# A change to a kernel

A Trainium2 kernel in raw Bass. Each change is traced through the code before it is run; then its result is given, and at the end why.

## The inputs

From the reference program:

~~~python
kernel_name = 'mk_sandwich_d2_jaxref_r4_0d4db4'
~~~

The reference program's inputs, by name, type and shape:

~~~text
L0_attn_x: float32 [2, 2048, 256]
L0_attn_rms1_w: float32 [256]
L0_attn_rms2_w: float32 [256]
L0_attn_W_in: float32 [1024, 256]
L0_attn_conv_w: float32 [512, 1, 4]
L0_attn_conv_b: float32 [512]
L0_attn_W_xproj: float32 [96, 512]
L0_attn_W_dt: float32 [512, 64]
L0_attn_b_dt: float32 [512]
L0_attn_A_log: float32 [512, 16]
L0_attn_D_skip: float32 [512]
L0_attn_W_out: float32 [256, 512]
L0_attn_W_router: float32 [8, 256]
L0_attn_gate_w: float32 [8, 512, 256]
L0_attn_up_w: float32 [8, 512, 256]
L0_attn_down_w: float32 [8, 256, 512]
L0_ffn_W_r: float32 [256, 256]
L0_ffn_W_k: float32 [256, 256]
L0_ffn_W_v: float32 [256, 256]
L0_ffn_mu_r: float32 [256]
L0_ffn_mu_k: float32 [256]
L1_attn_w_qkv: float32 [768, 256]
L1_attn_b_qkv: float32 [768]
L1_attn_w_o: float32 [256, 256]
L1_attn_b_o: float32 [256]
L1_ffn_ln1_weight: float32 [256]
L1_ffn_ln1_bias: float32 [256]
L1_ffn_ln2_weight: float32 [256]
L1_ffn_ln2_bias: float32 [256]
L1_ffn_qkv_weight: float32 [384, 256]
L1_ffn_proj_weight: float32 [256, 256]
L1_ffn_router_weight: float32 [8, 256]
L1_ffn_moe_w1: float32 [8, 256, 512]
L1_ffn_moe_w2: float32 [8, 512, 256]
~~~

## The kernel

This version passes the check below. Parts that the changes do not touch are left out, as marked.

~~~python
import concourse.bass as bass
from concourse import mybir
from contextlib import ExitStack
fp32 = mybir.dt.float32
bf16 = mybir.dt.bfloat16
i32 = mybir.dt.int32
u32 = mybir.dt.uint32
ALU = mybir.AluOpType
ACT = mybir.ActivationFunctionType
AX = mybir.AxisListType
P = 128
D = 256
DC = D // P
B, L = 2, 2048
TILES = B * L // P
BT = L // P
ED = 512
EC = ED // P
NS = 16
R = 64
KC = 4
T = 512
# ... lines 23 to 26 left out
FC = FF // P
# ... lines 28 to 36 left out
    def __init__(self, eng, sem, base=0, pad=None):
        self.eng, self.sem, self.n, self.base, self.pad = eng, sem, 0, base, pad
# ... lines 39 to 50 left out
    def sb(self, name, shape, dt=fp32):
        return self.ctx.enter_context(self.nc.sbuf_tensor(f"{self.tag}_{name}", shape, dt))
    def ps(self, name, shape, dt=fp32):
        return self.ctx.enter_context(self.nc.psum_tensor(f"{self.tag}_{name}", shape, dt))
    def sem(self, name):
        s = self.nc.alloc_semaphore(name=f"{self.tag}_{name}")
        self.sems.append(s)
        return s
# ... lines 59 to 96 left out
def mamba_phase(nc, io, per):
    H, LG, R2, ident = per.H, per.LG, per.R2, per.ident
    NBUF = 4
    with ExitStack() as ctx:
        m = Mem(nc, ctx, "a", per.sems)
        w_z = m.sb("w_z", [P, DC, ED])
        w_x = m.sb("w_x", [P, KC, DC, ED])
        w_proj = m.sb("w_proj", [P, EC, R + 2 * NS])
        w_dt = m.sb("w_dt", [R, ED])
        w_out = m.sb("w_out", [P, EC, D])
# ... lines 107 to 112 stand in the diff
        a_neg = m.sb("a_neg", [P, EC, NS])
        diag_d = m.sb("diag_d", [P, EC, P])
        halfneg = m.sb("halfneg", [P, TJ, 2])
        mv = m.sb("mv", [P, TJ, 2])
        st = m.sb("st", [P, TJ, 6])
        pad = m.sb("pad", [P, 8])
        pv = m.sb("pv", [P, TJ, 2])
        neg = m.sb("neg", [P, TJ])
# ... lines 121 to 129 left out
        hT = m.sb("hT", [P, DC, KC - 1 + T])
        halo = [m.sb(f"halo{s}", [P, DC, KC - 1]) for s in range(2)]
        xc = [m.sb(f"xc{s}", [P, EC, T]) for s in range(2)]
        z = [m.sb(f"z{s}", [P, EC, T]) for s in range(2)]
        delta = [m.sb(f"delta{s}", [P, EC, T]) for s in range(2)]
        u = [m.sb(f"u{s}", [P, EC, T]) for s in range(2)]
        b_bc = m.sb("b_bc", [P, NBUF, T])
        c_tok = [m.sb(f"c_tok{s}", [P, TJ, NS]) for s in range(2)]
        hs = [m.sb(f"hs{k}", [P, EC, T]) for k in range(NBUF)]
        carry = m.sb("carry", [P, 2, EC, NS])
        acc = [m.sb(f"acc{s}", [P, TJ, ED]) for s in range(2)]
        part = m.sb("part", [P, 2, TJ // 2, ED])
        w_m = hs[0][:, 0:DC, :]
# ... lines 143 to 145 left out
        fx = m.ps("fx", [P, T])
        fy = m.ps("fy", [P, T])
        s_w = m.sem("weights")
        s_wm = m.sem("conv_weights")
        s_wx = m.sem("tap_weights")
# ... lines 151 to 163 left out
        s_hn = m.sem("hn")
        s_xn = m.sem("layer_norm")
        s_halo = m.sem("halo")
        s_full = {"X": m.sem("x_task_full"), "Y": m.sem("y_task_full")}
        s_free = {"X": m.sem("x_task_free"), "Y": m.sem("y_task_free")}
        s_zc = m.sem("z_silu")
        s_xc = m.sem("xc")
# ... lines 171 to 176 stand in the diff
        s_ln = m.sem("ln")
        s_delta = m.sem("delta")
        s_u = m.sem("u")
        s_da = m.sem("dA")
        s_dbx = m.sem("dBx")
        s_scan = m.sem("scan")
        s_turn = m.sem("h_transposed")
# ... lines 184 to 195 left out
        EARLY = {2: ["f1"], 3: ["xc0.1"], 4: ["xc0.3"], 5: ["xc1.0"], 6: ["xc1.3"], 7: ["xc2.2"], 8: ["xc3.1"],
                 10: ["dt.2", "dt.3"], 11: ["d2", "d3"], 13: ["z0"], 14: ["z3"], 15: ["r"]}
        LATE = {1: ["y0", "f0"], 2: ["y1", "xc0.0"], 3: ["y2", "xc0.2"], 4: ["y3"], 5: ["xc1.1", "xc1.2"], 6: ["xc2.0", "xc2.1"],
                7: ["xc2.3", "xc3.0"], 8: ["xc3.2", "xc3.3"], 9: ["dt.0", "dt.1"], 10: ["d0", "d1"], 11: ["ct"], 12: ["o1"], 13: ["z1", "z2"],
                14: ["g0", "g1"]}
        BETWEEN = {12: ["o0"]}
        MID_ACT = {1: ["norms"], 2: ["f1"], 10: ["dt"], 11: ["d2", "d3"], 13: ["z0"], 14: ["x1", "z2", "z3"]}
        END_ACT = {0: ["moments"], 1: ["f0"], 4: ["xc0"], 5: ["own"], 6: ["xc1"], 7: ["xc2"], 8: ["silus"], 10: ["d0", "d1"],
                   11: ["exp", "round", "ct"], 12: ["ln"], 13: ["z1"], 14: ["g0", "g1"], 15: ["rows"]}
        LEAD, SHORT = 2, ()
# ... lines 206 to 212 stand in the diff
            return [t.split(".")[0] for t in names if side(t) == b and ("." not in t or t.endswith(".0"))]
        SEQ = {b: [t for n in range(NS) for t in first_parts(EARLY.get(n, []) + BETWEEN.get(n, []) + LATE.get(n, []), b)] for b in "XY"}
        FSEQ = {b: [t for t in FRONT if side(t) == b] for b in "XY"}
        OFF = (1, 3)
        ON = tuple(j for j in range(TJ) if j not in OFF)
        ND, NO, ADDS = len(ON), len(OFF), NS - 1
        def count(name, U):
            b = side(name)
            if U is None:
                return FSEQ[b].index(name) + 1
            return lin(U, len(SEQ[b]), len(FSEQ[b]) + SEQ[b].index(name) + 1)
        def h2T_of(s):
            return acc[s][:, 0:DC, :]
        def loaded(U, n):
            return lin(U, 16 * (NS // NBUF), 16 * (n // NBUF + 1))
        def turned(U, n, j):
            return lin(U, NS * TJ, TJ * n + j + 1 + TURNED)
        def summed_count(U, n, j):
            return lin(U, NS * ND, ND * n + ON.index(j) + 1 + ND)
        def part_count(U, n, j):
            return lin(U, NS * NO, NO * n + OFF.index(j) + 1 + NO)
# ... lines 234 to 240 stand in the diff
        def unit(i, hf):
            return (2, hf, i)
        def after(U):
            return (U[0], U[1] + 1, U[2])
        def before(U):
            return (U[0], U[1] - 1, U[2])
        block = ctx.enter_context(nc.Block())
        @block.sync
        def _(sp):
            xv = io["L0_attn_x"].rearrange("b (j p) d -> p (b j) d", p=P)
# ... lines 251 to 257 stand in the diff
            for t0, t1 in ((BT, BT + TJ), (TJ, BT), (BT + TJ, TILES)):
                sp.dma_start(H[:, t0:t1, :], xv[:, t0:t1, :]).then_inc(s_xr, 16)
            rv = io["norm_rows"].rearrange("(t p) d -> p t d", p=P)
            sp.sem_inc(s_rst, 16)
            def store_b(s, q):
                rows = slice(q * NS // 2, (q + 1) * NS // 2)
                sp.dma_start(io["b_rows"][s, rows, :], dbc[R + q * NS // 2:R + (q + 1) * NS // 2, :]).then_inc(s_bst, 16)
            def load_b(n, s):
                sp.dma_start(b_bc[:, n % NBUF, :], io["b_rows"][s, n:n + 1, :].broadcast_to([P, T])).then_inc(s_bl[n % NBUF], 16)
            sp.wait_ge(s_free["Y"], FSEQ["Y"].index("dt") + 1)
# ... lines 268 to 272 left out
            with sp.Fori(0, NB) as i:
                for hf in range(2):
                    U = unit(i, hf)
                    F = after(U)
                    for n in range(NS):
                        if n == NS - NBUF:
                            sp.wait_ge(s_free["Y"], count("dt", U))
                            store_b(1 - hf, 0)
                        sp.wait_ge(s_dbx, lin(U, 2 * NS, 2 * n + 2))
# ... lines 282 to 289 left out
            for k in range(NBUF):
                sp.wait_ge(s_bl[k], 16 * (2 * NB * (NS // NBUF) + 1))
# ... lines 292 to 295 left out
        def _(pool):
# ... lines 297 to 299 left out
            pool.memset(acc[1][:], 0.0).then_inc(s_const, 1)
            pool.memset(xc[1][:], 0.0).then_inc(s_prep, 1)
            pool.memset(part[:], 0.0).then_inc(s_const, 1)
            pool.wait_ge(s_const, 4)
            pool.sem_inc(s_prep, 1)
            def front_power(F, s):
# ... lines 306 to 308 left out
                pool.tensor_tensor(nb[s][:], pw[s][:], neg[:].unsqueeze(2).broadcast_to([P, TJ, 2]), ALU.mult).then_inc(s_pw, 1)
            def front_u(F, s, q):
                half = slice(2 * q, 2 * q + 2)
                pool.wait_ge(s_delta, lin(F, 2, q + 1))
                pool.tensor_tensor(u[s][:, half, :], delta[s][:, half, :], xc[s][:, half, :], ALU.mult).then_inc(s_u, 1)
# ... lines 314 to 322 left out
            def product(U, n, q, s):
                k, width = n % NBUF, 1 if n in SHORT else 2
                for c in range(2 * q, 2 * q + 2, width):
                    w = slice(c, c + width)
                    last = pool.tensor_tensor(hs[k][:, w, :], u[s][:, w, :], b_bc[:, k:k + 1, :].broadcast_to([P, width, T]), ALU.mult)
                last.then_inc(s_dbx, 1)
            def add(U, n, s):
                if n == 1:
                    return
                pool.wait_ge(s_part, part_count(U, n, OFF[-1]))
                pool.wait_ge(s_add, added_count(U, n, 1))
                pool.sem_inc(s_go, 1)
                pool.dma_start(acc[s][:, OFF[0]:TJ:2, :], part[:, n % 2], accum_op=ALU.add).then_inc(s_add, 16)
            F0 = (0, 0, None)
            front_power(F0, 0)
            for k in range(2):
# ... lines 339 to 350 stand in the diff
                    product(F0, n, q, 0)
            with pool.Fori(0, NB) as i:
                for hf in range(2):
                    U = unit(i, hf)
                    F = after(U)
                    tile0 = i * TJ + (BT - TJ if hf == 0 else 0)
                    for n in range(NS):
                        ahead = n + LEAD
                        if ahead == NS:
                            pool.wait_ge(s_u, lin(F, 2, 2))
                        pool.wait_ge(s_turn, lin(U, NS * TJ, TJ * (ahead - 2) + TURNED))
                        pool.wait_ge(s_carry, lin(U, NS, ahead - 2 + KEPT))
                        pool.wait_ge(s_bl[ahead % NBUF], loaded(U, ahead))
                        if n == 13:
                            pool.wait_ge(s_sub, lin(F, 2, 2))
# ... lines 366 to 375 left out
                        if n == 13:
                            pool.wait_ge(s_xc, lin(F, 1, 1))
                            pool.wait_ge(s_free[side("xc3")], count("xc3", U))
# ... lines 379 to 387 left out
        def _(act):
            link = Link(act, s_a)
            def moments(F):
# ... lines 391 to 393 left out
                act.activation(pv[:, :, 1], mv[:, :, 1], ACT.Copy, scale=1.0 + EPS_RMS, bias=EPS_LN * EPS_RMS).then_inc(s_pv, 1)
# ... lines 395 to 404 left out
            def evac(name, U, F, s, silu=False):
                b = side(name)
                ps = fx if b == "X" else fy
                done = s_free[b]
                act.wait_ge(s_full[b], count(name, U))
                k = int(name[-1]) if name[-1].isdigit() else 0
                if name in ("f0", "f1"):
                    act.activation(hT[:, k, KC - 1:], ps[:], ACT.Copy, scale=rms1[:, k:k + 1]).then_inc(done, 1)
                    if name == "f1":
                        act.wait_ge(s_free[side("f0")], count("f0", U))
                        act.wait_ge(s_free[side("f1")], count("f1", U))
                        act.activation(hT[:, :, 0:KC - 1], halo[s][:], ACT.Copy).then_inc(s_halo, 1)
                        act.wait_ge(s_halo, lin(F, 2, 1))
                        act.activation(halo[s][:], hT[:, :, T:], ACT.Copy).then_inc(s_halo, 1)
                elif name[:2] == "xc":
                    if silu:
                        act.activation(xc[s][:, k, :], ps[:], ACT.Silu, bias=conv_b[:, k:k + 1]).then_inc(done, 1)
                    else:
                        act.activation(xc[s][:, k, :], ps[:], ACT.Copy).then_inc(done, 1)
                elif name[0] == "z":
                    act.activation(z[s][:, k, :], ps[:], ACT.Copy).then_inc(done, 1)
                elif name == "dt":
                    if U is not None:
                        act.wait_ge(s_bst, lin(U, 32, 32))
                    act.activation(dbc[:], ps[0:R + 2 * NS, :], ACT.Copy).then_inc(done, 1)
                elif name[0] == "d":
                    act.activation(u[s][:, k, :], ps[:], ACT.Abs, bias=b_dt[:, k:k + 1]).then_inc(s_sp, 1)
                    act.activation(delta[s][:, k, :], ps[:], ACT.Relu, bias=b_dt[:, k:k + 1]).then_inc(done, 1)
                elif name == "ct":
                    act.activation(c_tok[s][:], ps[:, 0:TJ * ROWS].rearrange("p (a n) -> p a n", n=ROWS)[:, :, R + NS:],
                                   ACT.Copy).then_inc(done, 1)
                elif name in ("g0", "g1"):
                    act.activation(h2T_of(s)[:, k, :], ps[:], ACT.Copy, scale=per.rms2[:, k:k + 1]).then_inc(done, 1)
            def copy_x1(tile0):
                for j in range(TJ):
                    last = act.activation(x1[:, j, :], H[:, bass.ds(tile0 + j, 1), :].rearrange("p a d -> p (a d)"), ACT.Copy)
                last.then_inc(s_h1, 1)
            def norm_rows(tile0):
                for j in range(TJ):
                    last = act.activation(x1[:, j, :], H[:, bass.ds(tile0 + j, 1), :].rearrange("p a d -> p (a d)"), ACT.Copy,
                                          scale=R2[:, bass.ds(tile0 + j, 1)])
                last.then_inc(s_rows, 1)
            def gates(U, s):
                for name in ("z2", "z3"):
                    act.wait_ge(s_free[side(name)], count(name, before(U)))
                act.activation(z[s][:], z[s][:], ACT.Silu).then_inc(s_zc, 1)
            def silus(U, F, s):
                for c in range(EC - 1):
                    act.wait_ge(s_free[side(f"xc{c}")], count(f"xc{c}", U))
# ... lines 454 to 459 stand in the diff
            def softplus_round(F, s):
                act.wait_ge(s_sp, lin(F, EC + 1, EC + 1))
                act.activation(acc[s][:].rearrange("p a b -> p (a b)"), u[s][:].rearrange("p a b -> p (a b)"), ACT.Copy,
                               bias=1.0).then_inc(s_q, 1)
            def softplus_ln(F, s):
                act.wait_ge(s_fix, lin(F, 2, 2))
                act.activation(u[s][:], u[s][:], ACT.Ln, bias=1.0).then_inc(s_ln, 1)
            def factor(U, n, c, s):
                k = n % NS
                act.wait_ge(s_scan, lin(U, NS * EC, (n - 1) * EC + c + 1 + SCANNED))
                act.activation(dA[c][:], delta[s][:, c, :], ACT.Exp, scale=a_neg[:, c, k:k + 1]).then_inc(s_da, 1)
            def weighted(U, n, j, s):
# ... lines 472 to 475 left out
                if n == 1:
                    act.wait_ge(s_free[side("ct")], count("ct", before(U)))
# ... lines 478 to 482 left out
                act.activation(to, hT_ps[j % 2][:], ACT.Copy, scale=c_tok[s][:, j, k:k + 1]).then_inc(s_part, 1)
            F0 = (0, 0, None)
            moments(F0)
            act.wait_ge(s_pw, 1)
            norms(0, 0)
            act.wait_ge(s_w, N_WEIGHTS)
            act.wait_ge(s_prep, N_PREP - 1 - EC)
            act.sem_inc(s_zc, 1)
            act.sem_inc(s_part, NO)
            for name in FRONT:
                if name == "xc0":
                    link(act.activation(a_neg[:], a_log[:], ACT.Exp))
# ... lines 495 to 512 stand in the diff
            with act.Fori(0, NB) as i:
                for hf in range(2):
                    U = unit(i, hf)
                    F = after(U)
                    tile0 = i * TJ + (BT - TJ if hf == 0 else 0)
                    def task(name):
                        if name == "exp":
                            softplus_exp(F, 1 - hf)
                        elif name == "round":
                            softplus_round(F, 1 - hf)
                        elif name == "ln":
                            softplus_ln(F, 1 - hf)
                        elif name == "x1":
                            copy_x1(tile0)
                        elif name == "moments":
# ... lines 528 to 540 left out
                    for n in range(NS):
                        here = hf if n else 1 - hf
                        there = hf if n + 1 < NS else 1 - hf
                        if n == NS - 1:
                            act.wait_ge(s_delta, lin(F, 2, 2))
# ... lines 546 to 550 left out
                        if n == 14:
                            for o in ("o0", "o1"):
                                act.wait_ge(s_free[side(o)], count(o, U))
                        act.activation(carry[:, here, :, (n - 1) % NS], hs[(n - 1) % NBUF][:, :, T - 1],
                                       ACT.Copy).then_inc(s_carry, 1)
# ... lines 556 to 573 left out
            act.wait_ge(s_free["Y"], len(FSEQ["Y"]) + 2 * NB * len(SEQ["Y"]) + 2)
            act.wait_ge(s_rst, 16 * (2 * NB + 1))
            copy_x1(TILES - TJ)
            for name in ("g0", "g1"):
                k = int(name[-1])
                act.wait_ge(s_full["Y"], len(FSEQ["Y"]) + 2 * NB * len(SEQ["Y"]) + 3 + k)
                act.activation(h2T_of(1)[:, k, :], fy[:], ACT.Copy, scale=per.rms2[:, k:k + 1]).then_inc(s_free["Y"], 1)
# ... lines 581 to 583 left out
        def _(dve):
            dve.memset(hs[NBUF - 1][:], 0.0).then_inc(s_prep, 1)
# ... lines 586 to 593 left out
            def flat(t, q):
                return t[:].rearrange("p a b -> p (a b)")[:, q * 2 * T:(q + 1) * 2 * T]
            def softplus_fix(F, s):
                dve.wait_ge(s_q, lin(F, 1, 1))
                for q in range(2):
                    dve.scalar_tensor_tensor(out=flat(acc[s], q), in0=flat(acc[s], q), scalar=-1.0, in1=flat(u[s], q),
                                             op0=ALU.add, op1=ALU.subtract).then_inc(s_fix, 1)
            def softplus_sub(F, s):
                for q in range(2):
                    dve.wait_ge(s_fix, lin(F, 2, q + 1))
                    dve.tensor_tensor(flat(delta[s], q), flat(delta[s], q), flat(acc[s], q), ALU.subtract).then_inc(s_sub, 1)
            def softplus_add(F, s):
                dve.wait_ge(s_ln, lin(F, 1, 1))
                for q in range(2):
                    dve.wait_ge(s_sub, lin(F, 2, q + 1))
                    dve.tensor_tensor(flat(delta[s], q), flat(delta[s], q), flat(u[s], q), ALU.add).then_inc(s_delta, 1)
            def gated(U, c, s):
                b = side(f"y{c}")
                dve.wait_ge(s_full[b], count(f"y{c}", U))
                if c == 0:
                    dve.wait_ge(s_zc, lin(U, 1, 1))
                dve.tensor_tensor(z[s][:, c, :], (fx if b == "X" else fy)[:], z[s][:, c, :], ALU.mult).then_inc(s_free[b], 1)
# ... lines 616 to 631 left out
            def summed(U, n, j, s):
# ... lines 633 to 637 left out
                if k == 0:
                    if j == 0:
                        dve.wait_ge(s_free[side("ct")], count("ct", before(U)))
                    dve.tensor_scalar(acc[s][:, j, :], hT_ps[j % 2][:], weight, None, ALU.mult).then_inc(s_acc, 1)
                    return
                dve.wait_ge(s_acc, lin(U, NS * ND, ND * (n - 1) + ON.index(j) + 1 + ND))
                dve.scalar_tensor_tensor(out=acc[s][:, j, :], in0=hT_ps[j % 2][:], scalar=weight,
                                         in1=acc[s][:, j, :], op0=ALU.mult, op1=ALU.add).then_inc(s_acc, 1)
            F0 = (0, 0, None)
            dve.wait_ge(s_x, 16)
            stats(0)
            dve.wait_ge(s_wm, 32)
            for k in range(KC):
                last = dve.tensor_tensor(w_x[:, k, :, :], w_m, taps[:, k:k + 1, :].broadcast_to([P, DC, ED]), ALU.mult)
            last.then_inc(s_wx, 1)
            dve.memset(c_tok[1][:], 0.0).then_inc(s_prep, 1)
            for s in range(2):
                dve.memset(halo[s][:], 0.0).then_inc(s_prep, 1)
# ... lines 656 to 664 stand in the diff
            pre = link.n
            with dve.Fori(0, NB) as i:
                link = Link(dve, s_d, i * PER_D + pre, pad)
                for hf in range(2):
                    U = unit(i, hf)
                    F = after(U)
                    tile0 = i * TJ + (BT - TJ if hf == 0 else 0)
                    for n in range(NS):
                        k = n % NBUF
                        here = hf if n else 1 - hf
                        def scan(c):
                            if c % 2 == 0:
                                dve.wait_ge(s_dbx, lin(U, 2 * NS, 2 * n + c // 2 + 1))
                            dve.wait_ge(s_da, lin(U, NS * EC, n * EC + c + 1))
                            dve.tensor_tensor_scan(hs[k][:, c, :], dA[c][:], hs[k][:, c, :],
# ... lines 680 to 689 left out
                        if n == 13:
                            dve.wait_ge(s_full["X"], count("o1", U))
                            residual(1, fx, tile0).then_inc(s_free["X"], 1)
                        if n == 14:
                            dve.wait_ge(s_free["X"], count("o1", U))
# ... lines 695 to 701 left out
                        if n == 12:
                            softplus_fix(F, 1 - hf)
                            softplus_sub(F, 1 - hf)
                            dve.wait_ge(s_full["Y"], count("o0", U))
                            dve.wait_ge(s_xn, lin(U, 1, 1))
                            residual(0, fy, tile0).then_inc(s_free["Y"], 1)
                        if n == 15:
                            dve.wait_ge(s_full["Y"], count("r", U))
                            dve.wait_ge(s_rr, lin(U, 1, 1))
                            logits(fy, tile0).then_inc(s_free["Y"], 1)
# ... lines 712 to 720 left out
            for half in range(2):
                dve.wait_ge(s_full["Y"], y_end + 1 + half)
                residual(half, fy, t_end).then_inc(s_free["Y"], 1)
            dve.wait_ge(s_free["Y"], y_end + 2)
            link = Link(dve, s_d, NB * PER_D + pre, pad)
            rms_stats(t_end, 2 * NB + 1)
            dve.wait_ge(s_full["Y"], y_end + 5)
            dve.wait_ge(s_rr, 2 * NB + 1)
            logits(fy, t_end).then_inc(s_free["Y"], 1)
        @block.tensor
        def _(pe):
            pe.sem_inc(s_turn, TURNED)
            def output(ps, c, s):
                pe.matmul(ps[:], diag_d[:, c, :], xc[s][:, c, :], start=True, stop=False)
                for j in range(TJ):
                    last = pe.matmul(ps[:, j * P:(j + 1) * P], acc[s][:, j, c * P:(c + 1) * P], ident[:],
                                     start=False, stop=j == TJ - 1)
                return last
            def run(name, U, F, s, ps, part_=None):
                k = int(name[-1]) if name[-1].isdigit() else 0
                if name in ("f0", "f1"):
# ... lines 742 to 747 stand in the diff
                            last = pe.matmul(ps[:], w_x[:, q, d, k * P:(k + 1) * P], hT[:, d, q:q + T],
                                             start=q == 0 and d == 0, stop=q == KC - 1 and d == DC - 1)
                elif name[0] == "z":
                    for d in range(DC):
                        last = pe.matmul(ps[:], w_z[:, d, k * P:(k + 1) * P], hT[:, d, KC - 1:], start=d == 0, stop=d == DC - 1)
                elif name == "dt":
                    pe.wait_ge(s_xc, lin(F, 1, 1))
                    for c in range(EC) if part_ is None else (part_,):
                        last = pe.matmul(ps[0:R + 2 * NS, :], w_proj[:, c, :], xc[s][:, c, :], start=c == 0, stop=c == EC - 1)
                elif name == "ct":
                    for j in range(TJ):
                        last = pe.transpose(ps[:, j * ROWS:(j + 1) * ROWS], dbc[:, j * P:(j + 1) * P], ident[0:ROWS, 0:ROWS])
                elif name[0] == "d":
                    last = pe.matmul(ps[:], w_dt[:, k * P:(k + 1) * P], dbc[0:R, :], start=True, stop=True)
# ... lines 762 to 777 left out
            def task(name, U, F, s):
                whole, _, part_ = name.partition(".")
                b = side(name)
                if part_ in ("", "0"):
                    if not (U is None and count(whole, U) == 1):
                        pe.wait_ge(s_free[b], count(whole, U) + -1)
                    if whole == "xc0":
                        pe.wait_ge(s_halo, lin(F, 2, 2))
                    if whole in ("d0", "ct"):
                        pe.wait_ge(s_free[side("dt")], count("dt", U))
# ... lines 788 to 790 left out
                    if whole == "o0":
                        pe.wait_ge(s_free[side("y3")], count("y3", U))
                    if whole == "g0":
                        pe.wait_ge(s_h1, lin(U, 1, 1))
                    if whole == "r":
                        for g in ("g0", "g1"):
                            pe.wait_ge(s_free[side(g)], count(g, U))
                last = run(whole, U, F, s, fx if b == "X" else fy, int(part_) if part_ else None)
                if part_ in ("", str(KC - 1)):
                    last.then_inc(s_full[b], 1)
            def turn(U, n, j):
                q, m_ = (j - 2, n) if j >= 2 else (j + 2, n - 1)
                if q in ON:
                    pe.wait_ge(s_acc, lin(U, NS * ND, ND * m_ + ON.index(q) + 1 + ND))
                else:
                    pe.wait_ge(s_part, lin(U, NS * NO, NO * m_ + OFF.index(q) + 1 + NO))
                if j == 0:
                    pe.wait_ge(s_scan, lin(U, NS * EC, n * EC + SCANNED))
                for c in range(EC):
                    last = pe.transpose(hT_ps[j % 2][:, c * P:(c + 1) * P], hs[(n - 1) % NBUF][:, c, j * P:(j + 1) * P], ident[:])
# ... lines 811 to 820 stand in the diff
                    F = after(U)
                    for n in range(NS):
                        turn(U, n, 0)
                        turn(U, n, 1)
                        for name in EARLY.get(n, []):
                            task(name, U, F, 1 - hf)
                        turn(U, n, 2)
                        for name in BETWEEN.get(n, []):
# ... lines 829 to 837 left out
            pe.wait_ge(s_da, 2 * NB * NS * EC + EC)
            for c in range(EC):
                output(dA[c], c, 1).then_inc(s_yl, 1)
            pe.wait_ge(s_yg, EC)
            y_end = len(FSEQ["Y"]) + 2 * NB * len(SEQ["Y"])
            for q, name in enumerate(("o0", "o1", "g0", "g1", "r")):
                pe.wait_ge(s_free["Y"], y_end + q)
                if name == "g0":
                    pe.wait_ge(s_h1, 2 * NB + 1)
                run(name, None, F0, 1, fy).then_inc(s_full["Y"], 1)
def routing_phase(nc, io, per, tag, load_weights):
# ... lines 849 to 853 left out
    with ExitStack() as ctx:
# ... lines 855 to 864 left out
        before = m.sb("before", [P, P], bf16)
# ... lines 866 to 929 left out
        def _(act):
            act.wait_ge(s_mx, 1)
            act.activation(prob[:], prob[:], ACT.Exp).then_inc(s_e, 1)
            act.wait_ge(s_c, 9)
            for q in range(CH):
# ... lines 935 to 940 left out
                act.activation(marks[:, t, 0, :], in_col[:, t, :], ACT.Copy, scale=part[:, 0:1]).then_inc(s_lane, 1)
                act.wait_ge(s_off, q + 1)
                act.activation(in_row[:, q * PT:q * PT + BY_ACT, :], off_row[q % 2][:], ACT.Relu, scale=-1.0, bias=1.0).then_inc(s_row, 1)
        @block.vector
        def _(dve):
# ... lines 946 to 949 left out
            dve.tensor_tensor(prob[:], LG[:], wide(mx[:]), ALU.subtract).then_inc(s_mx, 1)
# ... lines 951 to 989 left out
            for q in range(CH):
                t = slice(q * PT, (q + 1) * PT)
                dve.tensor_tensor(in_col[:, t, :], lanes[:, 0:NP].unsqueeze(1).broadcast_to([P, PT, NP]),
                                  col[:, t].unsqueeze(2).broadcast_to([P, PT, NP]), ALU.is_equal).then_inc(s_col, 1)
# ... lines 994 to 1014 left out
        def _(pe):
            pe.wait_ge(s_c, 9)
            pe.wait_ge(s_pick, 1)
            flat = picks[:].rearrange("p a e -> p (a e)")
            pe.matmul(rank_ps[:], before[:], flat, start=True, stop=True)
            pe.matmul(total_ps[:], ones[:], flat, start=True, stop=True).then_inc(s_rank, 1)
# ... lines 1021 to 1027 left out
def moe_phase(nc, io, per, tag, w_up, w_gate, w_down, scale, shift):
    NSTEP = STEPS
    NX, LAG = 4, 6
    with ExitStack() as ctx:
# ... lines 1032 to 1037 left out
        hT = [m.sb(f"hT{k}", [P, FC, P]) for k in range(2)]
# ... lines 1039 to 1049 left out
        s_hT = m.sem("hT")
# ... lines 1051 to 1092 left out
        def _(act):
            def head(s, k, n):
                act.wait_ge(s_up, at(s, 1))
                if w_gate is not None:
                    if n is None or n >= 2:
                        act.wait_ge(s_hT, at(s, -1))
                    act.activation(gs[k][:], g_ps[k][:], ACT.Silu).then_inc(s_gs, 1)
                else:
                    if n is None or n >= 2:
                        act.wait_ge(s_y, at(s, -1))
                    act.activation(hT[k][:], u_ps[k][:], ACT.Gelu_apprx_tanh).then_inc(s_hT, 1)
            def gate_copy(s, k):
                e = act.value_load(per.plan[0:1, bass.ds(at(s), 1)], min_val=0, max_val=E - 1)
                act.activation(wg[k][:], w_gate[:, :, bass.ds(e * FF, FF)], ACT.Copy).then_inc(s_wg, 1)
# ... lines 1107 to 1115 left out
        def _(dve):
# ... lines 1117 to 1131 left out
            def body(s, k, n):
                x_in(s, k, n)
                if n != 0:
                    p, kp, np_ = (s[0], s[1] - 1, s[2]), 1 - k, None if n is None else n - 1
                    if w_gate is not None:
# ... lines 1137 to 1139 left out
                        dve.tensor_tensor(hT[kp][:], gs[kp][:], u_ps[kp][:], ALU.mult).then_inc(s_hT, 1)
# ... lines 1141 to 1143 left out
            if w_gate is not None:
# ... lines 1145 to 1147 left out
                dve.tensor_tensor(hT[kp][:], gs[kp][:], u_ps[kp][:], ALU.mult).then_inc(s_hT, 1)
# ... lines 1149 to 1188 left out
class Residual:
# ... lines 1190 to 1198 left out
        self.half = m.sb("r_neghalf", [P, TJ])
# ... lines 1200 to 1214 left out
        link(last, padded=True)
# ... lines 1216 to 1220 left out
    def constants(self, pool):
        pool.memset(self.half[:], -0.5).then_inc(self.s_half, 1)
        pool.wait_ge(self.s_half, 1)
    def inverse(self, pool, U, s):
        pool.wait_ge(self.s_mv, lin(U, 1, 1))
        pool.tensor_tensor(self.rs[s][:], self.v[s][:], self.half[:], ALU.pow).then_inc(self.s_pow, 1)
        pool.wait_ge(self.s_pow, lin(U, 1, 1))
        pool.tensor_tensor(self.nb[s][:], self.rs[s][:], self.neg[s][:], ALU.mult).then_inc(self.s_rs, 1)
    def scale(self, act, U, s):
        act.wait_ge(self.s_rs, lin(U, 1, 1))
        for j in range(TJ):
            last = act.activation(self.r[s][:, j, :], self.r[s][:, j, :], ACT.Identity,
                                  scale=self.rs[s][:, j:j + 1], bias=self.nb[s][:, j:j + 1])
        last.then_inc(self.s_sc, 1)
    def add(self, dve, link, U, s, t0, old=None):
# ... lines 1236 to 1245 left out
        link(last, padded=True)
        for j in range(TJ):
            last = dve.bn_aggr(self.agg2[:, j, :], self.st2[:, j, :])
        link(last, padded=True)
        dve.tensor_copy(self.per.MV[:, bass.ds(t0, TJ), :], self.agg2[:])
        last = dve.tensor_scalar(self.v2[s][:, 0, :], self.agg2[:, :, 1], EPS_LN, None, ALU.add)
# ... lines 1252 to 1259 left out
def combine_phase(nc, io, per, tag, x, x_in=None, store=None):
    NBUF = 3
# ... lines 1262 to 1335 left out
def mix_phase(nc, io, per, x, x_in, G):
# ... lines 1337 to 1339 left out
    NBUF = 3
    with ExitStack() as ctx:
# ... lines 1342 to 1344 left out
        half = m.sb("neghalf", [P, TJ])
# ... lines 1346 to 1367 left out
        s_w = m.sem("weights")
# ... lines 1369 to 1402 left out
        def flat(t):
            return t.rearrange("p a d -> p (a d)")
        @block.sync
        def _(sp):
            for t, n in ((w_r, "w_r"), (w_k, "w_k"), (w_v, "w_v"), (mu, "mu")):
                sp.dma_start(t[:], io[n]).then_inc(s_w, 16)
# ... lines 1409 to 1474 left out
        def _(act):
# ... lines 1476 to 1479 left out
            def scale(k, u, r):
# ... lines 1481 to 1591 left out
        def _(pe):
# ... lines 1593 to 1598 left out
            pe.wait_ge(s_w, 64)
# ... lines 1600 to 1637 left out
def attention_matrix_phase(nc, io, per, G):
    with ExitStack() as ctx:
# ... lines 1640 to 1655 left out
        s_w = m.sem("weights")
        s_c = m.sem("const")
        s_pe = m.sem("product")
# ... lines 1659 to 1663 left out
        def _(sp):
            for t, n in ((w_kT, "att_w_kT"), (w_vT, "att_w_vT"), (w_q, "att_w_q"), (w_oT, "att_w_oT"),
                         (b_rows, "att_b_rows"), (b_q, "att_b_q")):
                sp.dma_start(t[:], io[n]).then_inc(s_w, 16)
            sp.wait_ge(s_w, N_W)
# ... lines 1669 to 1673 left out
        def _(dve):
# ... lines 1675 to 1690 left out
            dve.wait_ge(s_w, N_W)
# ... lines 1692 to 1701 left out
        def _(pe):
            pe.wait_ge(s_w, N_W)
            def product(b, lhsT, rhs, extra=None):
                for o in range(DC):
                    for c in range(DC):
                        last = pe.matmul(q_ps[b][:, o, :], lhsT[:, c, o * P:(o + 1) * P], rhs[:, c, :],
                                         start=c == 0, stop=c == DC - 1 and extra is None)
                    if extra is not None:
                        last = extra(b, o)
                return last
# ... lines 1712 to 1738 left out
def attend_phase(nc, io, per, x):
# ... lines 1740 to 1745 left out
    with ExitStack() as ctx:
        m = Mem(nc, ctx, "p", per.sems)
        w_qkv = m.sb("w_qkv", [P, DC, D + 2 * KV])
        w_proj = m.sb("w_proj", [P, DC, D])
# ... lines 1750 to 1753 left out
        half = m.sb("neghalf", [P, 2 * Q])
# ... lines 1755 to 1789 left out
        s_w = m.sem("weights")
# ... lines 1791 to 1807 left out
        s_q = m.sem("qkv_psum")
# ... lines 1809 to 1832 left out
        def _(sp):
            for t, n in ((w_qkv, "w_qkv"), (w_proj, "w_proj"), (ln_w, "ln1_w"), (ln_b, "ln1_b"), (w_router, "w_router1"),
                         (per.ln2_w, "ln2_w"), (per.ln2_b, "ln2_b")):
                sp.dma_start(t[:], io[n]).then_inc(s_w, 16)
            sp.wait_ge(s_w, 16 * 7)
# ... lines 1838 to 1846 left out
        def _(pool):
            pool.memset(ones[:], 1.0).then_inc(s_c, 1)
            pool.memset(half[:], -0.5).then_inc(s_c, 1)
# ... lines 1850 to 1855 left out
            for n in range(N + LATE_R):
# ... lines 1857 to 1862 left out
                if has(n) and not has(n - LATE_P - 1):
                    s = n % 2
                    pool.wait_ge(s_mv, n + 1)
                    pool.tensor_tensor(r_rs[s][:], r_v[s][:], half[:], ALU.pow).then_inc(s_pow, 1)
# ... lines 1867 to 1873 left out
                if has(n) and has(n - LATE_P - 1):
                    s = n % 2
                    pool.wait_ge(s_mv, n + 1)
                    pool.tensor_tensor(r_rs[s][:], r_v[s][:], half[:], ALU.pow).then_inc(s_pow, 1)
# ... lines 1878 to 1884 left out
        def _(act):
# ... lines 1886 to 1893 left out
            def copy_applied(U, b):
                act.wait_ge(s_l, B * U + b + 1)
                act.activation(halves(r[U % 2][:])[:, b, :], l_ps[:].rearrange("p k d -> p (k d)"), ACT.Copy).then_inc(s_lc, 1)
            act.wait_ge(s_row, 1)
            for b in range(B):
                act.activation(row[b][:], o_ps[b][:], ACT.Copy).then_inc(s_rowc, 1)
            copy_turned("l", 0, aT[0])
            act.wait_ge(s_w, 16 * 7)
            for n in range(N + LATE_R):
# ... lines 1903 to 1911 left out
                if has(n - 1):
                    act.wait_ge(s_rs, n)
                    s = (n - 1) % 2
                    for q in range(2 * Q):
                        last = act.activation(r[s][:, q, :], r[s][:, q, :], ACT.Identity, scale=r_rs[s][:, q:q + 1],
                                              bias=r_nb[s][:, q:q + 1])
                    last.then_inc(s_sc, 1)
                if has(p):
                    if p >= 1:
                        act.wait_ge(s_q, Q * p)
# ... lines 1922 to 1924 left out
                if has(p):
                    if p >= 2:
                        act.wait_ge(s_att, p - 1)
                    for q in range(Q):
                        act.wait_ge(s_q, Q * p + q + 1)
                        act.activation(qkv[p % 2][:, q, :], q_ps[q][:], ACT.Copy).then_inc(s_qc, 1)
# ... lines 1931 to 1945 left out
                if has(p):
                    act.wait_ge(s_sh, p + 1)
                    act.activation(ex[:], sh[:], ACT.Exp, scale=float(HD) ** -0.5).then_inc(s_ex, 1)
        @block.vector
        def _(dve):
# ... lines 1951 to 2000 left out
            for n in range(N + LATE_R):
# ... lines 2002 to 2063 left out
                if has(p):
                    dve.wait_ge(s_d, c_mx)
                    dve.tensor_tensor(sh[:], sc[:], mx[:].unsqueeze(1).broadcast_to(wide), ALU.subtract).then_inc(s_sh, 1)
# ... lines 2067 to 2084 left out
        def _(pe):
# ... lines 2086 to 2111 left out
            pe.wait_ge(s_w, 16 * 7)
            for n in range(N + LATE_R):
# ... lines 2114 to 2125 left out
                if has(p):
                    copied("p", p)
                    for q in range(Q):
# ... lines 2129 to 2136 left out
                        last.then_inc(s_q, 1)
# ... lines 2138 to 2165 left out
def _layout(inputs):
    import numpy as np
    g = {k: np.asarray(v) for k, v in inputs.items()}
    def kmaj(w):
        k, n = w.shape
        return np.ascontiguousarray(w.reshape(k // 128, 128, n).transpose(1, 0, 2))
    def feat(v):
        return np.ascontiguousarray(v.reshape(-1, 128).T)
    o = {"L0_attn_x": g["L0_attn_x"]}
# ... lines 2175 to 2180 stand in the diff
    o["w_proj0"] = kmaj(xp)
    o["w_dt"] = np.ascontiguousarray(g["L0_attn_W_dt"].T)
    o["b_dt"], o["d_skip"] = feat(g["L0_attn_b_dt"]), feat(g["L0_attn_D_skip"])
    o["w_out"] = kmaj(g["L0_attn_W_out"].T)
    o["w_router0"] = kmaj(g["L0_attn_W_router"].T)
    def experts(w):
        e, k, n = w.shape
# ... lines 2188 to 2191 left out
    for n in "rkv":
        o[f"w_{n}"] = kmaj(g[f"L0_ffn_W_{n}"].T)
# ... lines 2194 to 2219 left out
def program(nc, io):
    with ExitStack() as ctx:
# ... lines 2222 to 2227 left out
        X = late.sb("residual", [P, TILES, D])
# ... lines 2229 to 2255 left out
~~~

## The check

Each version is built for the chip and then run in the instruction-level simulator with its race detector on. The run must end, and the outputs must be finite and agree with the reference within bounds. A version can fail by a data race, a semaphore race, a deadlock, NaN or inf, wrong values, a read of memory that it has not written, or a refusal by the build. The simulator fills memory that was never written with NaN and refuses most reads of bytes that still belong to an earlier tile.

## Change 1, to the kernel above

~~~diff
--- before.py
+++ after.py
@@ -107,6 +107,7 @@
         w_router = m.sb("w_router", [P, DC, E])
         rms1 = m.sb("rms1", [P, DC])
         conv_b = m.sb("conv_b", [P, EC])
+        conv_t = m.sb("conv_t", [P, EC, KC])
         b_dt = m.sb("b_dt", [P, EC])
         d_skip = m.sb("d_skip", [P, EC])
         a_log = m.sb("a_log", [P, EC, NS])
@@ -171,6 +172,9 @@
         s_bst = m.sem("b_rows_stored")
         s_bl = [m.sem(f"b_loaded{k}") for k in range(NBUF)]
         s_sp = m.sem("softplus_parts")
+        s_first = m.sem("first_softplus_half")
+        s_silu = m.sem("first_silu")
+        s_first_u = m.sem("first_products")
         s_q = m.sem("softplus_rounded")
         s_fix = m.sem("softplus_fix")
         s_sub = m.sem("softplus_fixed")
@@ -206,7 +210,7 @@
         NEXT_ACT = {3: ["gates"]}
         LONG_END = (8, 10, 11)
         ON_X = ("f0", "f1", "xc0", "xc1", "xc3", "d0", "d2", "ct", "o1", "z1", "z3", "g1")
-        FRONT = ["f0", "f1", "xc0", "xc1", "xc2", "xc3", "dt", "d0", "d1", "d2", "d3", "ct", "z0", "z1", "z2", "z3"]
+        FRONT = ["f0", "f1", "xc0", "xc2", "xc1", "xc3", "dt", "d0", "d1", "d2", "d3", "ct", "z0", "z1", "z2", "z3"]
         def side(name):
             return "X" if name.split(".")[0] in ON_X else "Y"
         def first_parts(names, b):
@@ -234,7 +238,7 @@
         def added_count(U, n, back=0):
             return lin(U, 16 * ADDS, 16 * ((n - 1 if n > 1 else 0) + 3 - back))
         ROWS = R + 2 * NS
-        N_WEIGHTS = 16 * 11
+        N_WEIGHTS = 16 * 12
         N_PREP = 1 + EC + 7
         PER_D = 2 * (2 + 2)
         SCANNED, TURNED, KEPT = EC, 8, 2 * NS
@@ -251,7 +255,7 @@
             sp.dma_start(H[:, 0:TJ, :], xv[:, 0:TJ, :]).then_inc(s_x, 16)
             sp.dma_start(w_m, io["w_in"][:, :, 0:ED]).then_inc(s_wm, 16)
             sp.dma_start(taps[:], io["conv_w"]).then_inc(s_wm, 16)
-            for t, n in ((rms1, "rms1"), (conv_b, "conv_b"), (w_proj, "w_proj0"), (w_dt, "w_dt"), (b_dt, "b_dt"),
+            for t, n in ((rms1, "rms1"), (conv_b, "conv_b"), (conv_t, "conv_t"), (w_proj, "w_proj0"), (w_dt, "w_dt"), (b_dt, "b_dt"),
                          (a_log, "a_log"), (d_skip, "d_skip"), (w_out, "w_out"), (per.rms2, "rms2"), (w_router, "w_router0")):
                 sp.dma_start(t[:], io[n]).then_inc(s_w, 16)
             sp.dma_start(w_z[:], io["w_in"][:, :, ED:]).then_inc(s_w, 16)
@@ -339,12 +343,13 @@
                 pool.dma_start(acc[1][:, OFF[0]:TJ:2, :], part[:, k], accum_op=ALU.add).then_inc(s_add, 16)
                 pool.wait_ge(s_add, 16 * (k + 1))
             pool.wait_ge(s_xc, 1)
-            for q in range(2):
-                front_u(F0, 0, q)
-                if q == 0:
-                    pool.wait_ge(s_bl[0], 16)
-                pool.wait_ge(s_u, q + 1)
-                product(F0, 0, q, 0)
+            pool.wait_ge(s_first_u, 2)
+            pool.sem_inc(s_u, 1)
+            pool.sem_inc(s_dbx, 1)
+            front_u(F0, 0, 1)
+            pool.wait_ge(s_bl[0], 16)
+            pool.wait_ge(s_u, 2)
+            product(F0, 0, 1, 0)
             for n in range(1, LEAD):
                 pool.wait_ge(s_bl[n], 16)
                 for q in range(2):
@@ -454,6 +459,34 @@
                     last = act.activation(xc[s][:, c, :], xc[s][:, c, :], ACT.Silu, bias=conv_b[:, c:c + 1])
                 last.then_inc(s_xc, 1)
                 evac("xc3", U, F, s, silu=True)
+            def first_taps_silu(name):
+                k = int(name[-1])
+                act.wait_ge(s_free[side(name)], count(name, None))
+                act.activation(xc[0][:, k, :], xc[0][:, k, :], ACT.Silu, bias=conv_b[:, k:k + 1]).then_inc(s_silu, 1)
+            def first_exp_round(q):
+                half = slice(2 * q, 2 * q + 2)
+                act.wait_ge(s_sp, 2 * q + 2)
+                e = act.activation(u[0][:, half, :], u[0][:, half, :], ACT.Exp, scale=-1.0)
+                if q == 0:
+                    e.then_inc(s_first, 1)
+                    act.wait_ge(s_first, 1)
+                else:
+                    e.then_inc(s_sp, 1)
+                    act.wait_ge(s_sp, EC + 1)
+                r = act.activation(acc[0][:].rearrange("p a b -> p (a b)")[:, q * 2 * T:(q + 1) * 2 * T],
+                                   u[0][:].rearrange("p a b -> p (a b)")[:, q * 2 * T:(q + 1) * 2 * T], ACT.Copy, bias=1.0)
+                if q == 0:
+                    r.then_inc(s_first, 1)
+                else:
+                    r.then_inc(s_q, 1)
+            def first_ln(q):
+                half = slice(2 * q, 2 * q + 2)
+                act.wait_ge(s_fix, q + 1)
+                e = act.activation(u[0][:, half, :], u[0][:, half, :], ACT.Ln, bias=1.0)
+                if q == 0:
+                    e.then_inc(s_first, 1)
+                else:
+                    e.then_inc(s_ln, 1)
             def softplus_exp(F, s):
                 act.wait_ge(s_sp, lin(F, EC + 1, EC))
                 act.activation(u[s][:], u[s][:], ACT.Exp, scale=-1.0).then_inc(s_sp, 1)
@@ -495,18 +528,22 @@
                     act.activation(a_neg[:], a_neg[:], ACT.Copy, scale=-1.0).then_inc(s_prep, 1)
                     for c in range(EC):
                         act.activation(diag_d[:, c, :], ident[:], ACT.Copy, scale=d_skip[:, c:c + 1]).then_inc(s_prep, 1)
+                if name == "d2":
+                    first_exp_round(0)
                 if name == "ct":
-                    softplus_exp(F0, 0)
-                    softplus_round(F0, 0)
+                    first_exp_round(1)
+                    for q in range(2):
+                        first_ln(q)
                 if name == "z0":
-                    softplus_ln(F0, 0)
                     for c in range(EC):
                         act.wait_ge(s_delta, c // 2 + 1)
                         act.activation(dA[c][:], delta[0][:, c, :], ACT.Exp, scale=a_neg[:, c, 0:1]).then_inc(s_da, 1)
-                evac(name, None, F0, 0, silu=True)
+                if name[:2] == "xc":
+                    first_taps_silu(name)
+                else:
+                    evac(name, None, F0, 0)
                 if name == "xc3":
-                    for b in "XY":
-                        act.wait_ge(s_free[b], max(FSEQ[b].index(t) for t in ("xc2", "xc3") if t in FSEQ[b]) + 1)
+                    act.wait_ge(s_silu, EC)
                     act.sem_inc(s_xc, 1)
             for b in "XY":
                 act.wait_ge(s_free[b], len(FSEQ[b]))
@@ -656,9 +693,42 @@
             dve.memset(carry[:], 0.0).then_inc(s_carry, KEPT)
             dve.sem_inc(s_scan, SCANNED)
             dve.sem_inc(s_acc, ND)
-            softplus_fix(F0, 0)
-            softplus_sub(F0, 0)
-            softplus_add(F0, 0)
+            dve.wait_ge(s_w, N_WEIGHTS)
+            for name in ("xc0", "xc2", "xc1", "xc3"):
+                c = int(name[-1])
+                ps = fx if side(name) == "X" else fy
+                dve.wait_ge(s_full[side(name)], count(name, None))
+                link(dve.tensor_scalar(xc[0][:, c, :], ps[:], conv_t[:, c, KC - 1:KC], None, ALU.mult))
+                for back in range(1, KC):
+                    tap = KC - 1 - back
+                    last = dve.scalar_tensor_tensor(out=xc[0][:, c, back:], in0=ps[:, 0:T - back], scalar=conv_t[:, c, tap:tap + 1],
+                                                    in1=xc[0][:, c, back:], op0=ALU.mult, op1=ALU.add)
+                    if back < KC - 1:
+                        link(last)
+                last.then_inc(s_free[side(name)], 1)
+            for q in range(2):
+                if q == 0:
+                    dve.wait_ge(s_first, 2)
+                else:
+                    dve.wait_ge(s_q, 1)
+                dve.scalar_tensor_tensor(out=flat(acc[0], q), in0=flat(acc[0], q), scalar=-1.0, in1=flat(u[0], q),
+                                         op0=ALU.add, op1=ALU.subtract).then_inc(s_fix, 1)
+                dve.wait_ge(s_fix, q + 1)
+                dve.tensor_tensor(flat(delta[0], q), flat(delta[0], q), flat(acc[0], q), ALU.subtract).then_inc(s_sub, 1)
+            for q in range(2):
+                if q == 0:
+                    dve.wait_ge(s_first, 3)
+                else:
+                    dve.wait_ge(s_ln, 1)
+                dve.wait_ge(s_sub, q + 1)
+                dve.tensor_tensor(flat(delta[0], q), flat(delta[0], q), flat(u[0], q), ALU.add).then_inc(s_delta, 1)
+                if q == 0:
+                    dve.wait_ge(s_delta, 1)
+                    dve.tensor_tensor(flat(u[0], 0), flat(delta[0], 0), flat(xc[0], 0), ALU.mult).then_inc(s_first_u, 1)
+                    dve.wait_ge(s_bl[0], 16)
+                    dve.wait_ge(s_first_u, 1)
+                    dve.tensor_tensor(hs[0][:, 0:2, :], u[0][:, 0:2, :], b_bc[:, 0:1, :].broadcast_to([P, 2, T]),
+                                      ALU.mult).then_inc(s_first_u, 1)
             dve.wait_ge(s_free[side("ct")], FSEQ[side("ct")].index("ct") + 1)
             dve.wait_ge(s_prep, N_PREP)
             dve.wait_ge(s_xr, 48)
@@ -742,6 +812,9 @@
                     pe.wait_ge(s_hn, lin(F, 1, 1))
                     for j in range(TJ):
                         last = pe.transpose(ps[:, j * P:(j + 1) * P], hn[:, j, k * P:(k + 1) * P], ident[:])
+                elif name[:2] == "xc" and U is None:
+                    for d in range(DC):
+                        last = pe.matmul(ps[:], w_m[:, d, k * P:(k + 1) * P], hT[:, d, KC - 1:], start=d == 0, stop=d == DC - 1)
                 elif name[:2] == "xc":
                     for q in range(KC) if part_ is None else (part_,):
                         for d in range(DC):
@@ -811,10 +884,11 @@
                 last.then_inc(s_turn, 1)
             F0 = (0, 0, None)
             pe.wait_ge(s_w, N_WEIGHTS)
-            pe.wait_ge(s_wx, 1)
+            pe.wait_ge(s_wm, 32)
             for name in FRONT:
                 task(name, None, F0, 0)
             pe.wait_ge(s_prep, N_PREP)
+            pe.wait_ge(s_wx, 1)
             with pe.Fori(0, NB) as i:
                 for hf in range(2):
                     U = unit(i, hf)
@@ -2175,6 +2249,7 @@
     o["w_in"] = kmaj(g["L0_attn_W_in"].T)
     o["rms1"], o["rms2"] = feat(g["L0_attn_rms1_w"]), feat(g["L0_attn_rms2_w"])
     o["conv_w"] = np.ascontiguousarray(np.broadcast_to(g["L0_attn_conv_w"][:, 0, :].T, (128, KC, ED)))
+    o["conv_t"] = kmaj(g["L0_attn_conv_w"][:, 0, :])
     o["conv_b"] = feat(g["L0_attn_conv_b"])
     o["a_log"] = kmaj(g["L0_attn_A_log"])
     xp = g["L0_attn_W_xproj"].T
~~~

### Trace

1. Hunks in order.
   - `conv_t` is a new SBUF tile [P, EC, KC], 64 bytes per partition.
   - Three semaphores are new: `s_first`, `s_silu`, `s_first_u`.
   - `FRONT` order becomes xc0, xc2, xc1, xc3.
   - `N_WEIGHTS` becomes 16*12, and `conv_t` joins the weight DMA list.
   - Pool's prologue leaves half 0 of `u[0]` and of the n=0 product to Vector.
   - Scalar gets `first_taps_silu`, `first_exp_round` and `first_ln`.
   - Vector gets the tap sums, split softplus, first `u` half and first `hs[0]` half.
   - Tensor multiplies by `w_m` in the front, waits `s_wm` 32 first and `s_wx` before the loop.
   - `_layout` adds `conv_t`.

2. Weight count. The list now has rms1, conv_b, conv_t, w_proj, w_dt, b_dt, a_log, d_skip, w_out, rms2, w_router: 11 DMAs, plus `w_z` makes 12. 12*16 = 192 = `N_WEIGHTS`. Waits for all of them are full counts.

3. Layout of `conv_t`. `conv_w[:, 0, :]` is (512, 4). `kmaj` gives reshape (4, 128, 4), transposed to (128, 4, 4) = [P, EC, KC]. `conv_t[:, c, tap]` is therefore channel c*128+p, tap `tap`, the same element that `conv_w` holds along its ED axis.

4. Is the tap arithmetic equal to the old one? The old path sums tap q over `hT[:, d, q:q+T]`, which is input t-(3-q). The new path puts tap 3 on `ps[t]`, then back=1 puts tap 2 into `xc[0][:, c, 1:]` from `ps[:, 0:511]`, and back=3 puts tap 0 into `3:` from `0:509`. The missing terms are multiples of the first halo, and `dve.memset(halo[s][:], 0.0)` makes it zero. The bias still enters through Silu. Values agree up to fp32 rounding.

5. Operands. `tensor_scalar` reads PSUM and writes SBUF; `scalar_tensor_tensor` has one PSUM input, one SBUF input and an SBUF [P,1] scalar. The PSUM page allows one PSUM tensor input for VectorE. In-place `in1` equals `out` exactly, and each step is separated by `link(...)`. The final tap increments `s_free`. `conv_t` is covered by `dve.wait_ge(s_w, N_WEIGHTS)`.

6. Side counts with the new order. FSEQ X is f0, f1, xc0, xc1, xc3, d0, d2, ct, z1, z3; Y is xc2, dt, d1, d3, z0, z2. Neither list changed. Vector waits X full 3, Y full 1, X full 4, X full 5. Tensor waits X free 2, none for xc2, X free 3, then 4. `s_free["X"]` 1 and 2 come from Scalar, 3 to 5 from Vector, and Vector's 3 needs full 3, which needs free 2. No wait can be met by a wrong engine. The fourth tap read completes before the bank is handed back.

7. Is `w_m` alive while Tensor reads it? It is `hs[0][:, 0:2, :]`, filled by DMA, and `pe.wait_ge(s_wm, 32)` covers both transfers. The new writer is Vector's `hs[0][:, 0:2, :]` product. Vector has waited `s_full` for all four xc tasks by then, so the reads are finished. Its own w_x reads precede on the same queue with many waits between. Pool writes only `hs[0][:, 2:4, :]` in its q=1 product.

8. Removal of `s_wx` from the front: who depended on it? `taps` is declared in left-out lines, and could share storage. Every later writer in the front (u, delta, acc, b_bc, hs) follows xc results, and these now come from Vector after its w_x operations. The loop's `w_x` reads follow `pe.wait_ge(s_wx, 1)`.

9. Silu. Scalar waits `s_free` for each name, then rewrites `xc[0]` slice k and increments `s_silu`. Four increments give `wait_ge(s_silu, EC)`, then `s_xc` becomes 1. Tensor's dt waits that.

10. Softplus half 0. d0 and d1 bring `s_sp` to 2; before evac of d2, `first_exp_round(0)` waits 2, Exp sets `s_first` 1, wait, Copy sets 2. Could Vector read `delta[0]` half 0 before the Relu of d1 landed? The Relu precedes Exp on Scalar, described as a strict FIFO, and the PSUM page separates issue from completion only for sequencer instructions. The prior round relied on a comparable chain, but that alone proves nothing; here Exp is waited for before Copy starts, with Relu ahead of both on one in-order datapath. Ordered.

11. Softplus half 1. At ct, `s_sp` 4 is waited, Exp makes it 5 = EC+1, Copy makes `s_q` 1. Vector's q=1 fix waits `s_q` 1. Counts end at fix 2, sub 2, delta 2, q 1, ln 1, the bases that `lin(F, ...)` had before. `first_ln(0)` waits `s_fix` 1, so Vector has read `u` half 0; it raises `s_first` to 3. `first_ln(1)` waits `s_fix` 2 and raises `s_ln`.

12. First `u`. Vector waits `s_first` 3, adds, waits `s_delta` 1, writes u half 0 from `xc[0]` half 0. Is the Silu visible? Scalar waited `s_silu` 4 long before its Ln, so `s_first` 3 carries it. `s_first_u` becomes 1, is waited, and the product makes it 2.

13. Pool. `wait_ge(s_first_u, 2)` precedes `sem_inc(s_u)` and `sem_inc(s_dbx)`, so a sequencer-only increment signals finished work. front_u q=1 waits `s_delta` 2 and makes `s_u` 2; the product makes `s_dbx` 2. For n=1 both halves of `u[0]` are covered. The reload of `b_bc` slot 0 needs `s_dbx` 2, hence after Vector's read; so `s_bl[0]` cannot pass 16 early.

14. Could it stall? Vector's `s_bl[0]` wait needs the B rows, stored after dt's evac, which needs only `s_xc`. Lines 268 to 272 are left out. Scalar at ct needs fix 1 and 2, both before that Vector wait. Scalar at z0 needs delta 2, after `s_ln`, already issued. The early `s_prep` threshold 7 is fed by memsets ahead of Vector's new wait.

15. Link base. `pre = link.n` follows the twelve new links, and both the loop and the tail use `+ pre`. PER_D concerns the loop only.

16. Space grows by 64 bytes and the total cannot be formed, since several tiles are left out. Three more semaphores are small beside the 256 on the core, of which some are reserved, though the live total is not visible.

17. Weighing: no printed line gives a fault. The riskiest new access is Vector's write over `w_m` in `hs[0]`, closed by `dve.wait_ge(s_full[side(name)], count(name, None))` for all four xc tasks. The forecast is that it passes, with the residue in space and unseen aliases.

Verdict before the run: it passes the check (chance of passing: 83 in 100).

### Result

The version passed the check. It also gave the right result on a Trainium2 chip.

## Why change 1 passed

A near version failed with a semaphore race:

~~~text
SemaphoreRace: SP (I-112) waits for semaphore $141 a_dBx >= 2, which can be met by DVE (I-2376) (incremented it to 1), Pool (I-307) (incremented it to 2) and also by Pool (I-307) (incremented it to 2), Pool (I-309) (incremented it to 3), Pool (I-310) (incremented it to 4), Pool (I-329) (incremented it to 5): on hardware the wait may pass after either.
~~~

From that version to this one:

~~~diff
--- before.py
+++ after.py
@@ -175,4 +175,5 @@
         s_first = m.sem("first_softplus_half")
         s_silu = m.sem("first_silu")
+        s_first_u = m.sem("first_products")
         s_q = m.sem("softplus_rounded")
         s_fix = m.sem("softplus_fix")
@@ -343,4 +344,7 @@
                 pool.wait_ge(s_add, 16 * (k + 1))
             pool.wait_ge(s_xc, 1)
+            pool.wait_ge(s_first_u, 2)
+            pool.sem_inc(s_u, 1)
+            pool.sem_inc(s_dbx, 1)
             front_u(F0, 0, 1)
             pool.wait_ge(s_bl[0], 16)
@@ -721,9 +725,9 @@
                 if q == 0:
                     dve.wait_ge(s_delta, 1)
-                    dve.tensor_tensor(flat(u[0], 0), flat(delta[0], 0), flat(xc[0], 0), ALU.mult).then_inc(s_u, 1)
-            dve.wait_ge(s_bl[0], 16)
-            dve.wait_ge(s_u, 1)
-            link(dve.tensor_tensor(hs[0][:, 0:2, :], u[0][:, 0:2, :], b_bc[:, 0:1, :].broadcast_to([P, 2, T]), ALU.mult))
-            dve.sem_inc(s_dbx, 1)
+                    dve.tensor_tensor(flat(u[0], 0), flat(delta[0], 0), flat(xc[0], 0), ALU.mult).then_inc(s_first_u, 1)
+                    dve.wait_ge(s_bl[0], 16)
+                    dve.wait_ge(s_first_u, 1)
+                    dve.tensor_tensor(hs[0][:, 0:2, :], u[0][:, 0:2, :], b_bc[:, 0:1, :].broadcast_to([P, 2, T]),
+                                      ALU.mult).then_inc(s_first_u, 1)
             dve.wait_ge(s_free[side("ct")], FSEQ[side("ct")].index("ct") + 1)
             dve.wait_ge(s_prep, N_PREP)
~~~

The easiest place to break is `s_dbx`, because half 0 of the first product moved from Pool to Vector while SP still waits for `s_dbx` at 2 before it reloads a B row.

In the near version Vector ran `dve.sem_inc(s_dbx, 1)` itself while Pool's products incremented the same semaphore, and nothing ordered the two. The message says SP's wait for `a_dBx >= 2` can be met by DVE (I-2376) then Pool (I-307), or by Pool increments alone (I-307, I-309 and later). In the second case SP could, as the code reads, overwrite a `b_bc` slot that Vector had not read.

The passing version gives Vector its own `s_first_u`: the `u` half raises it to 1, the product to 2. Pool runs `pool.wait_ge(s_first_u, 2)`, then `pool.sem_inc(s_u, 1)` and `pool.sem_inc(s_dbx, 1)`, then its own half. In the printed lines Pool alone now increments `s_dbx`, so a value of 2 means both halves are done. The rule is that an increment which a wait does not count, but which could stand in for one that it counts, must be ordered after the wait or after the increments that it counts; in the near version Pool (I-309) was ordered neither after SP's wait nor after Vector's increment.

`s_u` also had two incrementing engines in the near version, Vector and Pool's `front_u`. The message does not name it, and there `front_u` waits for `s_delta` 2, which Vector raises with an add issued after its `u` half on the same in-order queue, so the printed lines show no fault on `s_u`.

The trace in hindsight. The forecast was right. Step 13 decided it: it quotes the wait for `s_first_u` 2 ahead of both `sem_inc`s and derives that the slot 0 reload follows Vector's read. It did not name the danger of two engines incrementing one semaphore, and step 17 ranked the `w_m` overwrite higher.
Step 8 is false: "Every later writer in the front (u, delta, acc, b_bc, hs) follows xc results". Pool's accumulating DMA into `acc[1]` stands before `pool.wait_ge(s_xc, 1)`.
The storage of `taps` (8), lines 268 to 272 and the early `s_prep` count (14), and space (16) rested on left-out lines; the build and check settle them for this version. Step 10's order of the Relu before Vector's read is inferred from FIFO issue.

To carry over. When part of a producer's work moves to another engine, check, for each wait on every semaphore it fed, that each increment the wait does not count, but which could stand in for one it counts, is ordered after the wait or after the increments it counts; here the new engine signals on its own semaphore and the old producer waits before incrementing the shared one.
